# A change to a kernel

A Trainium2 kernel in raw Bass. Each change is traced through the code before it is run; then its result is given, and at the end why.

## The inputs

The reference program's inputs, by name, type and shape:

~~~text
x: float32 [8, 128, 256]
fside_S2_0: float32 [128]
ctx_2048: float32 [8, 128, 256]
mask_SxS2_bc0: bool [128, 128]
mask_BxS2_bk0: bool [8, 128]
L0_attn_Wq: float32 [256, 256]
L0_attn_Wk: float32 [256, 256]
L0_attn_Wv: float32 [256, 256]
L0_attn_Wo: float32 [256, 256]
L0_attn_bo: float32 [256]
L0_xattn_k: float32 [16, 256]
L0_ffn_shared_w1: float32 [2, 256, 176]
L0_ffn_shared_b1: float32 [2, 176]
L0_ffn_shared_w2: float32 [2, 176, 256]
L0_ffn_shared_b2: float32 [2, 256]
L0_ffn_routed_w1: float32 [16, 256, 176]
L0_ffn_routed_b1: float32 [16, 176]
L0_ffn_routed_w2: float32 [16, 176, 256]
L0_ffn_routed_b2: float32 [16, 256]
L0_ffn_centroids: float32 [16, 256]
L0_ffn_bias: float32 [16]
L1_attn_Wq: float32 [256, 256]
L1_attn_bq: float32 [256]
L1_attn_Wk: float32 [256, 256]
L1_attn_bk: float32 [256]
L1_attn_Wv: float32 [256, 256]
L1_attn_bv: float32 [256]
L1_attn_Wo: float32 [256, 256]
L1_attn_bo: float32 [256]
L1_xattn_Wq: float32 [256, 256]
L1_xattn_bq: float32 [256]
L1_xattn_Wk: float32 [64, 256]
L1_xattn_bk: float32 [64]
L1_xattn_Wv: float32 [64, 256]
L1_xattn_bv: float32 [64]
L1_xattn_Wo: float32 [256, 256]
L1_xattn_bo: float32 [256]
L1_ffn_router_w: float32 [32, 256]
L1_ffn_e_bias: float32 [32]
L1_ffn_W_gate: float32 [32, 256, 128]
L1_ffn_W_up: float32 [32, 256, 128]
L1_ffn_W_down: float32 [32, 128, 256]
L1_ffn_shared_gate: float32 [256, 256]
L1_ffn_shared_up: float32 [256, 256]
L1_ffn_shared_down: float32 [256, 256]
~~~

## The kernel

This version passes the check below. Parts that the changes do not touch are left out, as marked.

~~~python
from contextlib import ExitStack
import concourse.bass as bass
from concourse import mybir
from concourse.alu_op_type import AluOpType as ALU
ACT = mybir.ActivationFunctionType
AX = mybir.AxisListType
F32 = mybir.dt.float32
BF16 = mybir.dt.bfloat16
F16 = mybir.dt.float16
U8 = mybir.dt.uint8
U16 = mybir.dt.uint16
P = 128
B = 8
D = 256
DC = D // P
T = B * P
EPS = 1e-5
NEG = -1.0e30
FAR = -3.0e38
HF = 512
NH = T // HF
CH, CI = 16, 8
NS, NR, FF, KR = 2, 16, 176, 4
# ... lines 24 to 27 left out
GROUP = 32
E1, I1, NG1, TKG, K1 = 32, 128, 8, 3, 4
CAP = -(-5 * T // (4 * E1))
SLOTS = E1 * CAP
SC = SLOTS // P
SCALE1 = 2.5
ESPAN = [(0, 11), (11, 22), (22, 32)]
WRING = 16
NSMALL = 157 + NB0 + 2 * DC * 64
NMASK = B * P + P
def decoder_kernel(nc, A, out):
    ctx = ExitStack()
    with ctx:
        def sb(name, shape, dt=F32):
            return ctx.enter_context(nc.sbuf_tensor(name, shape, dt))
        sems = {}
        def S(name):
            if name not in sems:
                sems[name] = ctx.enter_context(nc.semaphore(name))
            return sems[name]
        X = sb("X", [P, B, D])
        xn = sb("xn", [P, B, D])
        xnT = sb("xnT", [P, DC, T])
        CT = sb("CT", [P, B, D])
        ctxT = sb("ctxT", [P, DC, T])
        wr0 = sb("wr0", [P, 2064])
        VX = sb("VX", [P, B, 64])
        WTs = [sb(f"WT{i}", [P, 4, DC, D]) for i in range(2)]
# ... lines 56 to 60 left out
        before = sb("before", [P, P], BF16)
# ... lines 62 to 85 left out
        EW = R1[:, 0:WRING * 3 * D].rearrange("p (e w) -> p e w", e=WRING)
        R2 = sb("R2", [P, 16384])
        def four_parts(t):
            return t.bitcast(F16).rearrange("p (s c t) -> p s c t", s=4, c=DC)
# ... lines 90 to 92 left out
        QS = R2[:, 4096:8192].bitcast(F16).rearrange("p (g t) -> p g t", g=8)
# ... lines 94 to 99 left out
        VC = VCz[:, 16:2064].rearrange("p (b h e) -> p b h e", b=B, h=8)
# ... lines 101 to 133 left out
        rs0 = R2[:, o + 1600:o + 1600 + B * 16].rearrange("p (b e) -> p b e", b=B)
        Pm = R2[:, 0:B * SLOTS // 2].bitcast(F16).rearrange("p (b s) -> p b s", b=B)
        PmT = R2[:, 5120:5120 + SC * T // 2].bitcast(F16).rearrange("p (k t) -> p k t", k=SC)
        Xp = R2[:, 10240:10240 + 2 * SLOTS].bitcast(F16).rearrange("p (n c s) -> p n c s", n=2, c=DC)
        yT = R2[:, 12800:12800 + 2 * SLOTS].rearrange("p (c s) -> p c s", c=DC)
        Y2 = R2[:, 0:SC * D].bitcast(F16).rearrange("p (n k d) -> p n k d", n=2, k=SC)
        w3 = R2[:, 15360:15360 + B * 48].bitcast(F16).rearrange("p (b e) -> p b e", b=B)
        slot_of = R2[:, 15744:15744 + SC * E1].rearrange("p (k e) -> p k e", k=SC)
        wslot = R2[:, 16064:16064 + SC]
        rs1 = wr0[:, 0:256].rearrange("p (b e) -> p b e", b=B)
        sb1 = wr0[:, 256:512].rearrange("p (b e) -> p b e", b=B)
        mk1 = wr0[:, 512:512 + B * 36].rearrange("p (b e) -> p b e", b=B)
# ... lines 146 to 154 left out
        VP = sb("VP", [P, 4096])
        VS = VP[:, :].rearrange("p (b h e) -> p b h e", b=B, h=16)
        Pb = VP[:, 0:2048].rearrange("p (a h k) -> p a h k", a=2, h=8)
        PT = VP[:, 2048:4096].rearrange("p (a k) -> p a k", a=4)
# ... lines 159 to 170 left out
        gact = ctxT[:, 0, :].rearrange("p (n t) -> p n t", n=2)
        uact = ctxT[:, 1, :].rearrange("p (n t) -> p n t", n=2)
        hs = CT[:, :, :].rearrange("p b d -> p (b d)").rearrange("p (c t) -> p c t", c=DC)
        esig = xnT[:, 0, 0:640].rearrange("p (n s) -> p n s", n=4)
        ef = xnT[:, 1, 0:640].rearrange("p (n s) -> p n s", n=4)
        eh = xnT[:, 0, 640:960].bitcast(F16).rearrange("p (n a s) -> p n a s", n=2, a=2)
        def two_experts(t):
            return t[:, 0:2 * 3 * D].bitcast(F16).rearrange("p (e a w) -> p e a w", e=2, a=2)
        EW16 = [two_experts(t_) for t_ in (
            xn[:, :, :].rearrange("p b d -> p (b d)"),
            WTs[0][:, :, :, :].rearrange("p a c d -> p (a c d)"),
            ctxT[:, :, :].rearrange("p c t -> p (c t)"),
            Pb[:, :, :, :].rearrange("p a h k -> p (a h k)"),
            wr0,
            PT[:, :, :].rearrange("p a k -> p (a k)"))]
        PS = ctx.enter_context(nc.psum_tensor("PS", [P, 8, 512], F32))
        def bank(i, n=512, parts=P):
            return PS[0:parts, i, 0:n]
        qk_scr = [nc.dram_tensor(f"qk_scr{i}", (4, D, T), F16, kind="Internal").ap() for i in range(3)]
        SELF0 = dict(n="a0", pair=pair0, LM=LMs, H=16, dv=16, upb=2, wt=0, sc=0.25, qb=0, vb=None, ob=0, KS=KSa)
        SELF1 = dict(n="a1", pair=pair1, LM=LMs, H=16, dv=16, upb=2, wt=1, sc=0.25, qb=1, vb=1, ob=2, KS=KSb)
        CROSS = dict(n="ax", LM=LMs, H=32, dv=8, upb=4, wt=0, sc=float(8.0 ** -0.5), qb=2, vb=3, ob=4, KS=KSx)
        ATTENTIONS = [SELF0, SELF1, CROSS]
        def past(c, event):
            total = 0
            for a in ATTENTIONS[:ATTENTIONS.index(c)]:
                units = a["upb"] * B
                total += {"qk_ps": 2 * 4, "qk_hi": 2 * 4, "qk": 2 * 4, "stacked": 16 * 12, "parked": 16 * 4,
                          "s": units, "st": units, "pv": units, "nT": units, "t1": units, "att": units,
                          "lm": 2 * units, "mx": 2 * units, "exp": 2 * units}.get(event, B)
            return total
        def unit_heads(c, u):
            if c is CROSS:
                gh, rp = divmod(u % 4, 2)
                return [(4 * (4 * gh + j) + 2 * rp + k, 32 * (2 * rp + k), 24, 4 * gh + j)
                        for k in range(2) for j in range(4)]
            return [(8 * (u % 2) + 2 * j + k, 64 * k, 48, 4 * (u % 2) + j) for k in range(2) for j in range(4)]
        def mask_of(c, b):
            return xmask[:, b, :] if c is CROSS else causal[:, :]
        def kv_head(c, h):
            return h // 4 if c["n"] == "ax" else h
        def turned(stage, b):
            if stage in (1, 4, 5):
                return PS[:, 5, 256:512]
            return bank((2 if stage == 3 and b < 4 else {0: 6, 2: 4, 3: 6}[stage]) + b % 2, 256)
        GE = 4
        NGR = E1 // GE
        GS = GE * CAP
        block = ctx.enter_context(nc.Block())
        @block.sync
        def _(sp):
            def load(dst, src, sem, **kw):
                sp.dma_start(dst, src, **kw).then_inc(S(sem), 16)
            for b in range(B):
                load(X[:, b, :], A["x"][:, b, :], f"x_loaded{b}")
            load(ctxT[:, :, :], A["ctxT"], "ctxT_loaded")
            def stack_rows(scr, to, parts, c, half, sem):
                dv = c["dv"]
                tiles = 4 if c is CROSS else 2
                pitch = P // tiles
                ts = slice(half * HF, (half + 1) * HF)
                for tile in range(tiles):
                    for term, part in enumerate(parts):
                        row = pitch * tile + dv * term
                        if to is KSx:
                            src = scr[part, 0:64, ts].rearrange("(g d) t -> d g t", g=8)
                        else:
                            src = scr[part, :, ts].rearrange("(g s d) t -> s d g t", g=8, s=tiles)[tile]
                        sp.dma_start(to[row:row + dv, :, ts], src).then_inc(S(sem), 16)
            def stack(c):
                scr = qk_scr[ATTENTIONS.index(c)]
                for half in range(NH):
                    ts = slice(half * HF, (half + 1) * HF)
                    sp.wait_ge(S("att_qk_hi"), past(c, "qk_hi") + 4 * (half + 1))
                    sp.wait_ge(S("att_qk"), past(c, "qk") + 4 * (half + 1))
                    for part in range(4):
                        sp.dma_start(scr[part, :, ts].rearrange("(c p) t -> p c t", p=P),
                                     c["pair"][:, part, :, ts]).then_inc(S(f"att_parked{half}"), 16)
                    sp.wait_ge(S(f"att_parked{half}"), past(c, "parked") + 64)
                    stack_rows(scr, QS, (0, 0, 1), c, half, f"att_stacked{half}")
                    stack_rows(scr, c["KS"], (2, 3, 2), c, half, f"att_stacked{half}")
# ... lines 252 to 255 left out
            load(WTs[1][:, :, :, :], A["wt_a1"], "w_a1")
            sp.wait_ge(S("att_st"), 2 * B)
            load(W1[:, :, :], A["w1"], "w_e0")
            load(W2[:, :, :], A["w2"], "w_e0")
            load(b2cat[:, :], A["b2"], "b_e0")
            load(m8[:, :], A["masks"], "b_ax")
            sp.wait_ge(S("kx_lo"), NH)
            for part in range(2):
                sp.dma_start(qk_scr[2][2 + part, 0:64, :], kx[:, part, :]).then_inc(S("kx_parked"), 16)
            sp.wait_ge(S("att_proj"), B)
            load(WTs[0][:, :, :, :], A["wt_ax"], "w_ax")
            stack(SELF1)
            sp.wait_ge(S("w16_hi"), 2 * NH * NB0)
            sp.wait_ge(S("w16_lo"), 2 * NH * NB0)
            sp.wait_ge(S("kx_parked"), 32)
            for half in range(NH):
                stack_rows(qk_scr[2], KSx, (2, 3, 2), CROSS, half, f"kx_stacked{half}")
            def expert(e):
                sl = e % WRING
                load(EW[:, sl, :], A["experts"][:, e, :], f"ew{sl // GE}")
            for e in range(10):
                expert(e)
            for half in range(NH):
                ts = slice(half * HF, (half + 1) * HF)
                sp.wait_ge(S("qx_hi"), 2 * (half + 1))
                sp.wait_ge(S("qx_lo"), 2 * (half + 1))
                for part in range(2):
                    sp.dma_start(qk_scr[2][part, :, ts].rearrange("(c p) t -> p c t", p=P),
                                 qx[:, part, :, ts]).then_inc(S(f"qx_parked{half}"), 16)
                sp.wait_ge(S(f"qx_parked{half}"), 32)
                sp.wait_ge(S("att_st"), past(CROSS, "st") - B * (1 - half))
                stack_rows(qk_scr[2], QS, (0, 0, 1), CROSS, half, f"qx_stacked{half}")
            sp.wait_ge(S("att_proj"), 2 * B)
            load(WTs[1][:, :, :, :], A["wt_s1"], "w_s1")
            sp.wait_ge(S("att_st"), past(CROSS, "st") + 4 * B)
            for e in range(10, E1):
                if e >= WRING and e % GE == 0:
                    sp.wait_ge(S("cwA_lo"), (e - WRING) // GE + 1)
                    sp.wait_ge(S("cwB_lo"), (e - WRING) // GE + 1)
                expert(e)
            for b in range(B):
                sp.wait_ge(S("x_updated"), 5 * B + b + 1)
                sp.dma_start(out[:, b, :], X[:, b, :]).then_inc(S("stored"), 16)
            sp.wait_ge(S("stored"), 16 * B)
        @block.gpsimd
        def _(pool):
            chain = [0]
            def link(ins):
                chain[0] += 1
                ins.then_inc(S("pool_chain"), 1)
                pool.wait_ge(S("pool_chain"), chain[0])
            g = nc.gpsimd
            link(g.memset(mhalf[:, :], -0.5))
            def rstd_of(stage, b, n=1):
                pool.wait_ge(S("var_ready"), stage * B + b + n)
                link(g.tensor_scalar(veps[:, b:b + n], mv[:, b:b + n, 1], EPS, None, ALU.add))
                g.tensor_tensor(rstd[:, b:b + n], veps[:, b:b + n], mhalf[:, :].broadcast_to([P, n]),
                                ALU.pow).then_inc(S("rstd"), n)
            def band(t, v, lo, hi, pattern, mult=1, fill0=1.0):
                link(g.memset(v, 1.0))
                link(g.affine_select(out=v, in_=v, compare_op=ALU.is_ge, fill=0.0, base=lo,
                                     pattern=pattern, channel_multiplier=mult))
                return g.affine_select(out=v, in_=v, compare_op=ALU.is_ge, fill=0.0, base=hi,
                                       pattern=[[-s, n] for s, n in pattern], channel_multiplier=-mult)
# ... lines 320 to 322 left out
            def add_row(c, stage, b):
                pool.wait_ge(S("rows"), 16)
                pool.wait_ge(S("ln_done"), stage * B + b + 1)
                g.tensor_tensor(X[:, b, :], X[:, b, :], bbc[:, c["ob"], :], ALU.add).then_inc(S("x_biased"), 1)
            def spreads(c, stage, then=None):
                upb = c["upb"]
                U = upb * B
# ... lines 330 to 390 left out
            def flat(b):
                pool.wait_ge(S("ln_done"), 2 * B + b + 1)
                g.tensor_tensor(X[:, b, :], X[:, b, :], xn[:, b, :], ALU.add).then_inc(S("x_flat"), 1)
# ... lines 394 to 402 left out
            for i in range(NH * NB0):
                blk = i % NB0
                m = P if blk < NB0 - 1 else LAST0
                pool.wait_ge(S("w16_hi"), 2 * i + 2)
                g.tensor_tensor(w1s[:, i % 4, 1, :, 0:m], W1[:, :, blk * P:blk * P + m], w1s[:, i % 4, 0, :, 0:m],
                                ALU.subtract).then_inc(S("w16_lo"), 1)
                g.tensor_tensor(w2s[0:m, i % 4, 1, :], W2[0:m, blk, :], w2s[0:m, i % 4, 0, :],
                                ALU.subtract).then_inc(S("w16_lo"), 1)
                if i == NB0 + 2:
                    rstd_of(3, 0, 4)
# ... lines 413 to 416 left out
            spreads(CROSS, 4)
            pool.wait_ge(S("att_proj"), 3 * B)
            band(slot_of, slot_of, 0, CAP - 1, [[P, SC], [-CAP, E1]]).then_inc(S("slot_of"), 1)
            for b in range(B):
                pool.wait_ge(S("xs_hi"), b + 1)
                g.tensor_tensor(xs[1][:, b, :], xn[:, b, :], xs[0][:, b, :], ALU.subtract).then_inc(S("xs_lo"), 1)
            for j in range(NH * DC):
                half, ic = divmod(j, DC)
                pool.wait_ge(S("s_up"), j + 1)
                g.tensor_tensor(hs[:, ic, half * HF:(half + 1) * HF], gact[:, j % 2, :], uact[:, j % 2, :],
                                ALU.mult).then_inc(S("hs"), 1)
            for gr in range(NGR):
                pool.wait_ge(S("cwB_hi"), gr + 1)
                w = EW16[2 * (gr % 3) + 1]
                e = GE * gr % WRING + 2
                g.tensor_tensor(w[:, :, 1, :], EW[:, e:e + 2, :], w[:, :, 0, :], ALU.subtract).then_inc(S("cwB_lo"), 1)
        @block.scalar
        def _(act):
            s = nc.scalar
            chain = [0]
            def link(ins):
                chain[0] += 1
                ins.then_inc(S("act_chain"), 1)
                act.wait_ge(S("act_chain"), chain[0])
            def xnt(stage, b):
                act.wait_ge(S("xnT_ps"), stage * B + b + 1)
                s.activation(xnT[:, :, b * P:(b + 1) * P], turned(stage, b).rearrange("p (c t) -> p c t", c=DC),
                             ACT.Copy).then_inc(S("xnT_ready"), 1)
            def prepare(c, stage):
                act.wait_ge(S("small"), 16)
                i = 0
                for half in range(NH):
                    for b in range(4 * half, 4 * half + 4):
                        xnt(stage, b)
                    for w in range(2):
                        for cc in range(DC):
                            i += 1
                            act.wait_ge(S("att_qk_ps"), past(c, "qk_ps") + i)
                            s.activation(c["pair"][:, 2 * w, cc, half * HF:(half + 1) * HF], bank(2 * w + cc), ACT.Identity,
                                         bias=bcol[:, c["qb"], 2 * w + cc:2 * w + cc + 1]).then_inc(S("att_qk_hi"), 1)
            def cross_keys():
                for half in range(NH):
                    act.wait_ge(S("kx_ps"), half + 1)
                    s.activation(kx[:, 0, half * HF:(half + 1) * HF], bank(6 + half, parts=64), ACT.Identity,
                                 bias=bcol[0:64, 2, 2:3]).then_inc(S("kx_hi"), 1)
            def cross_queries(half):
                for cc in range(DC):
                    act.wait_ge(S("qx_ps"), DC * half + cc + 1)
                    s.activation(qx[:, 0, cc, half * HF:(half + 1) * HF], bank(2 * half + cc), ACT.Identity,
                                 bias=bcol[:, 2, cc:cc + 1]).then_inc(S("qx_hi"), 1)
            def attention(c, stage):
                n, H, dv, upb = c["n"], c["H"], c["dv"], c["upb"]
                cross = n == "ax"
                U = upb * B
# ... lines 471 to 524 left out
            def block_high(i):
                blk = i % NB0
                m = P if blk < NB0 - 1 else LAST0
                if i >= 4:
                    act.wait_ge(S("down0"), i - 3)
                s.activation(w1s[:, i % 4, 0, :, 0:m], W1[:, :, blk * P:blk * P + m], ACT.Copy).then_inc(S("w16_hi"), 1)
                s.activation(w2s[0:m, i % 4, 0, :], W2[0:m, blk, :], ACT.Copy).then_inc(S("w16_hi"), 1)
# ... lines 532 to 547 left out
            act.wait_ge(S("score1_ps"), 1)
            s.activation(rs1, bank(2, B * E1).rearrange("p (b e) -> p b e", b=B), ACT.Sigmoid).then_inc(S("score1"), 1)
            for b in range(B):
                s.activation(xs[0][:, b, :], xn[:, b, :], ACT.Copy).then_inc(S("xs_hi"), 1)
            def shared(j):
                act.wait_ge(S("s_ps"), j + 1)
                if j >= 2:
                    act.wait_ge(S("hs"), j - 1)
                s.activation(gact[:, j % 2, :], bank(4 + 2 * (j % 2)), ACT.Silu).then_inc(S("s_gate"), 1)
                s.activation(uact[:, j % 2, :], bank(5 + 2 * (j % 2)), ACT.Copy).then_inc(S("s_up"), 1)
            def high_parts(gr):
                act.wait_ge(S(f"ew{gr % 4}"), 16 * GE * (gr // 4 + 1))
                if gr == 0:
                    act.wait_ge(S("xs_lo"), B)
                elif gr == 1:
                    act.wait_ge(S("hs"), NH * DC)
                elif gr == 2:
                    act.wait_ge(S("wslot"), 2)
                else:
                    act.wait_ge(S("y_ps"), gr - 2)
                e = GE * gr % WRING
                s.activation(EW16[2 * (gr % 3)][:, :, 0, :], EW[:, e:e + 2, :], ACT.Copy).then_inc(S("cwA_hi"), 1)
            for j in range(NH * DC):
                shared(j)
            high_parts(0)
            high_parts(1)
            act.wait_ge(S("gather_ps"), 1)
            for k, (e0, e1) in enumerate(ESPAN):
                for dc in range(DC):
                    s.activation(Xp[:, 0, dc, e0 * CAP:e1 * CAP], bank(2 * k + dc, (e1 - e0) * CAP),
                                 ACT.Copy).then_inc(S("Xp_hi"), 1)
            for gr in range(NGR):
                act.wait_ge(S("eup_ps"), gr + 1)
                s.activation(esig[:, gr % 4, :], bank(gr % 2, GS), ACT.Silu).then_inc(S("esig"), 1)
                for k in ([gr] if gr < NGR - 1 else range(gr, SC)):
                    act.wait_ge(S("PmT_ps"), k + 1)
                    s.activation(PmT[:, k, :], PS[:, 6 + k % 2, :].bitcast(F16), ACT.Copy).then_inc(S("PmT"), 1)
                if gr + 2 < NGR:
                    high_parts(gr + 2)
            for k in range(SC):
                act.wait_ge(S("Y_ps"), k + 1)
                s.activation(Y2[:, 0, k, :], bank(4 + k % 4, D), ACT.Copy,
                             scale=wslot[:, k:k + 1]).then_inc(S("y_hi"), 1)
        @block.vector
        def _(dve):
            v = nc.vector
            chain = [0]
            def link(ins):
                chain[0] += 1
                ins.then_inc(S("dve_chain"), 1)
                dve.wait_ge(S("dve_chain"), chain[0])
            def variance(b):
                link(v.bn_stats(stats[:, b, :], X[:, b, :]))
                v.bn_aggr(mv[:, b, :], stats[:, b, :]).then_inc(S("var_ready"), 1)
            def add_to_x(b, src):
                x = X[:, b, :]
                v.tensor_tensor(x, x, src, ALU.add).then_inc(S("x_updated"), 1)
            def update(b, stage, src):
                add_to_x(b, src)
                if stage < 5:
                    dve.wait_ge(S("x_updated"), stage * B + b + 1)
                    variance(b)
            def normalise(stage, b):
                dve.wait_ge(S("rstd"), stage * B + b + 1)
                v.tensor_scalar(xn[:, b, :], X[:, b, :], mv[:, b, 0:1], rstd[:, b:b + 1], ALU.subtract,
                                ALU.mult).then_inc(S("ln_done"), 1)
# ... lines 614 to 648 left out
            def cross_keys():
                for half in range(NH):
                    ts = slice(half * HF, (half + 1) * HF)
                    dve.wait_ge(S("kx_hi"), half + 1)
                    v.scalar_tensor_tensor(kx[:, 1, ts], bank(6 + half, parts=64), bcol[0:64, 2, 2:3], kx[:, 0, ts],
                                           ALU.add, ALU.subtract).then_inc(S("kx_lo"), 1)
                dve.wait_ge(S("vx_ps"), 1)
                v.tensor_tensor(VX[:, :, :], bank(3).rearrange("p (b e) -> p b e", b=B),
                                bbc[:, 3, 0:64].unsqueeze(1).broadcast_to([P, B, 64]), ALU.add).then_inc(S("vx"), 1)
            def cross_values():
                link(v.memset(VCz, 0.0))
                v.memset(VC[:, :, :, 8:16], 1.0).then_inc(S("vc"), 1)
                dve.wait_ge(S("vx"), 1)
                v.tensor_copy(VC[:, :, :, 0:8], VX[:, :, :].rearrange("p b (h e) -> p b h e", h=8)).then_inc(S("vc"), 1)
                dve.wait_ge(S("b_ax"), 16)
                link(v.tensor_tensor(xmask[:, :, :], mk8[:, :, :],
                                     mq8[:, :].unsqueeze(1).broadcast_to([P, B, P]), ALU.max))
                v.tensor_scalar(xmask[:, :, :], xmask[:, :, :], NEG, None, ALU.mult).then_inc(S("xmask"), 1)
            def cross_queries(half):
                for cc in range(DC):
                    dve.wait_ge(S("qx_hi"), DC * half + cc + 1)
                    v.scalar_tensor_tensor(qx[:, 1, cc, half * HF:(half + 1) * HF], bank(2 * half + cc),
                                           bcol[:, 2, cc:cc + 1], qx[:, 0, cc, half * HF:(half + 1) * HF],
                                           ALU.add, ALU.subtract).then_inc(S("qx_lo"), 1)
            def attention(c, stage):
                n, H, dv, upb = c["n"], c["H"], c["dv"], c["upb"]
                cross = n == "ax"
                U = upb * B
# ... lines 677 to 726 left out
            def skipped(b):
                dve.wait_ge(S("skip_ps"), b + 1)
                v.tensor_tensor(wb[:, b, :], CT[:, b, :], bank(4 + b % 2, 256), ALU.mult).then_inc(S("wb_ready"), 1)
# ... lines 730 to 852 left out
            for part in range(3):
                link(v.tensor_copy(w3[:, :, part * E1:(part + 1) * E1], gt1))
                if part < 2:
                    link(v.tensor_tensor(gt1, gt1, w3[:, :, part * E1:(part + 1) * E1], ALU.subtract))
            v.memset(su1, 0.0).then_inc(S("w3"), 1)
            def split_weights(gr):
                dve.wait_ge(S(f"ew{gr % 4}"), 16 * GE * (gr // 4 + 1))
                if gr >= 3:
                    dve.wait_ge(S("y_ps"), gr - 2)
                e = GE * gr % WRING
                v.tensor_copy(EW16[2 * (gr % 3) + 1][:, :, 0, :], EW[:, e + 2:e + 4, :]).then_inc(S("cwB_hi"), 1)
                w = EW16[2 * (gr % 3)]
                dve.wait_ge(S("cwA_hi"), gr + 1)
                v.tensor_tensor(w[:, :, 1, :], EW[:, e:e + 2, :], w[:, :, 0, :], ALU.subtract).then_inc(S("cwA_lo"), 1)
            split_weights(0)
            split_weights(1)
            dve.wait_ge(S("gather_ps"), 1)
            for k, (e0, e1) in enumerate(ESPAN):
                for dc in range(DC):
                    dve.wait_ge(S("Xp_hi"), DC * k + dc + 1)
                    v.tensor_tensor(Xp[:, 1, dc, e0 * CAP:e1 * CAP], bank(2 * k + dc, (e1 - e0) * CAP),
                                    Xp[:, 0, dc, e0 * CAP:e1 * CAP], ALU.subtract).then_inc(S("Xp_lo"), 1)
            dve.wait_ge(S("slot_of"), 1)
            for hb in range(2):
                dve.wait_ge(S("wslot_ps"), hb + 1)
# ... lines 878 to 881 left out
                link(ins)
                v.tensor_reduce(wslot[:, 5 * hb:5 * hb + 5], wprod, AX.XY, ALU.add).then_inc(S("wslot"), 1)
                dve.wait_ge(S("wslot"), hb + 1)
            for gr in range(NGR):
                dve.wait_ge(S("esig"), gr + 1)
                link(v.tensor_tensor(ef[:, gr % 4, :], esig[:, gr % 4, :], PS[:, gr % 2, 256:256 + GS], ALU.mult))
                link(v.tensor_copy(eh[:, gr % 2, 0, :], ef[:, gr % 4, :]))
                v.tensor_tensor(eh[:, gr % 2, 1, :], ef[:, gr % 4, :], eh[:, gr % 2, 0, :],
                                ALU.subtract).then_inc(S("eh"), 1)
                if gr >= 1:
                    k = gr - 1
                    dve.wait_ge(S("y_ps"), k + 1)
                    v.tensor_copy(yT[:, :, k * GS:(k + 1) * GS], PS[:, 2 + k % 2, 0:2 * GS].rearrange("p (c s) -> p c s", c=DC)).then_inc(S("yT"), 1)
                if gr + 2 < NGR:
                    split_weights(gr + 2)
            k = NGR - 1
            dve.wait_ge(S("y_ps"), k + 1)
            v.tensor_copy(yT[:, :, k * GS:(k + 1) * GS], PS[:, 2 + k % 2, 0:2 * GS].rearrange("p (c s) -> p c s", c=DC)).then_inc(S("yT"), 1)
            for k in range(SC):
                dve.wait_ge(S("y_hi"), k + 1)
                v.scalar_tensor_tensor(Y2[:, 1, k, :], bank(4 + k % 4, D), wslot[:, k:k + 1],
                                       Y2[:, 0, k, :], ALU.mult, ALU.subtract).then_inc(S("y_lo"), 1)
            for b in range(B):
                dve.wait_ge(S("e1_out"), b + 1)
                update(b, 5, bank(b % 4, 256))
        @block.tensor
        def _(pe):
            PRODUCTS = ((0, 0), (0, 1), (1, 0))
            def mm(o_, l, r, start, stop):
                return nc.tensor.matmul(o_, l, r, start=start, stop=stop)
            def tr(o_, i_):
                k = i_.shape[0]
                return nc.tensor.transpose(o_, i_, ident[0:k, 0:k])
            def keep_busy(n, i=7):
                w = ident[:, :].bitcast(BF16)
                for _ in range(n):
                    mm(bank(i, 256), w[:, 0:P], w, True, True)
            def xnt(stage, b):
                i = stage * B + b
                pe.wait_ge(S("ln_done"), i + 1)
                if b >= 2:
                    pe.wait_ge(S("xnT_ready"), i - 1)
                for cc in range(DC):
                    ins = tr(turned(stage, b)[:, cc * P:(cc + 1) * P], xn[:, b, cc * P:(cc + 1) * P])
                ins.then_inc(S("xnT_ps"), 1)
            def prepare(c, stage):
                WT = WTs[c["wt"]]
# ... lines 929 to 957 left out
            def cross_keys():
                pe.wait_ge(S("x_updated"), 2 * B)
                for half in range(NH):
                    for dc in range(DC):
                        ins = mm(bank(6 + half, parts=64), wkv[:, 0, dc, :], ctxT[:, dc, half * HF:(half + 1) * HF], dc == 0, dc == 1)
                    ins.then_inc(S("kx_ps"), 1)
                for b in range(B):
                    for dc in range(DC):
                        ins = mm(PS[:, 3, b * 64:(b + 1) * 64], ctxT[:, dc, b * P:(b + 1) * P], wkv[:, 1, dc, :], dc == 0, dc == 1)
                ins.then_inc(S("vx_ps"), 1)
            def cross_queries(half):
                pe.wait_ge(S("w_ax"), 16)
                pe.wait_ge(S("xnT_ready"), 4 * B + 4 * (half + 1))
                for cc in range(DC):
                    for dc in range(DC):
                        ins = mm(bank(2 * half + cc), WTs[0][:, 0, dc, cc * P:(cc + 1) * P],
                                 xnT[:, dc, half * HF:(half + 1) * HF], dc == 0, dc == 1)
                    ins.then_inc(S("qx_ps"), 1)
            def attention(c, stage):
                n, H, dv, upb = c["n"], c["H"], c["dv"], c["upb"]
                cross = n == "ax"
                WT = WTs[c["wt"]]
# ... lines 980 to 993 left out
                def scores(u):
                    ts = slice(u // upb * P, (u // upb + 1) * P)
                    for j in range(4):
                        for k in range(2):
                            _, row, rows, idx = unit_heads(c, u)[4 * k + j]
                            ins = mm(PS[:, k, j * P:(j + 1) * P], QS[row:row + rows, idx, ts],
                                     c["KS"][row:row + rows, idx, ts], False, j == 3)
                    ins.then_inc(S("att_s"), 1)
                def less_max(u):
                    for k in range(2):
                        i = 2 * u + k
                        pe.wait_ge(S("att_lm"), past(c, "lm") + i + 1)
                        if i >= 3:
                            pe.wait_ge(S("att_exp"), past(c, "exp") + i - 2)
                        for j in range(4):
                            mm(PS[:, 2 + i % 3, j * P:(j + 1) * P],
                               c["LM"][:, u % 3, 4 * k + j, :], negidb[:, :], j == 0, False)
                def scores_by_key(u):
                    ts = slice(u // upb * P, (u // upb + 1) * P)
                    for j in range(4):
                        for k in range(2):
                            _, row, rows, idx = unit_heads(c, u)[4 * k + j]
                            ins = mm(PS[:, 2 + (2 * u + k) % 3, j * P:(j + 1) * P], c["KS"][row:row + rows, idx, ts],
                                     QS[row:row + rows, idx, ts], False, j == 3)
                    ins.then_inc(S("att_st"), 1)
# ... lines 1019 to 1032 left out
                U = upb * B
# ... lines 1034 to 1188 left out
            WT = WTs[1]
# ... lines 1190 to 1216 left out
            ins.then_inc(S("gather_ps"), 1)
            pe.wait_ge(S("w3"), 1)
            for k in range(SC):
                for b in range(B):
                    ins = mm(PS[:, 6 + k // 5, k % 5 * 96:(k % 5 + 1) * 96], Pm[:, b, k * P:(k + 1) * P], w3[:, b, :],
                             b == 0, b == B - 1)
                if k % 5 == 4:
                    ins.then_inc(S("wslot_ps"), 1)
            def turn_onehots(k):
                if k < 2:
                    pe.wait_ge(S("wslot"), k + 1)
                else:
                    pe.wait_ge(S("PmT"), k - 1)
                o_ = PS[:, 6 + k % 2, :].bitcast(F16)
                for b in range(B):
                    ins = nc.tensor.transpose(o_[:, b * P:(b + 1) * P], Pm[:, b, k * P:(k + 1) * P], identh[:, :])
                ins.then_inc(S("PmT_ps"), 1)
            def expert_up(gr):
                pe.wait_ge(S("cwA_lo"), gr + 1)
                pe.wait_ge(S("cwB_lo"), gr + 1)
                if gr >= 2:
                    pe.wait_ge(S("eh"), gr - 1)
                for q in range(GE):
                    e = GE * gr + q
                    W = EW16[2 * (gr % 3) + q // 2][:, q % 2]
                    for w in range(2):
                        for dc in range(DC):
                            for pw, px in PRODUCTS:
                                ins = mm(PS[:, gr % 2, 256 * w + q * CAP:256 * w + (q + 1) * CAP],
                                         W[:, pw, w * D + dc * P:w * D + (dc + 1) * P],
                                         Xp[:, px, dc, e * CAP:(e + 1) * CAP], dc == 0 and pw + px == 0, dc == 1 and pw == 1)
                ins.then_inc(S("eup_ps"), 1)
            def expert_down(gr):
                pe.wait_ge(S("eh"), gr + 1)
                if gr >= 2:
                    pe.wait_ge(S("yT"), gr - 1)
                for q in range(GE):
                    W = EW16[2 * (gr % 3) + q // 2][:, q % 2]
                    for dc in range(DC):
                        for pw, ph in PRODUCTS:
                            ins = mm(PS[:, 2 + gr % 2, dc * GS + q * CAP:dc * GS + (q + 1) * CAP],
                                     W[:, pw, 2 * D + dc * P:2 * D + (dc + 1) * P],
                                     eh[:, gr % 2, ph, q * CAP:(q + 1) * CAP], pw + ph == 0, pw == 1)
                ins.then_inc(S("y_ps"), 1)
            pe.wait_ge(S("Xp_hi"), 2 * len(ESPAN))
            pe.wait_ge(S("Xp_lo"), 2 * len(ESPAN))
            expert_up(0)
            for gr in range(NGR):
                if gr + 1 < NGR:
                    expert_up(gr + 1)
                for k in ([gr] if gr < NGR - 1 else range(gr, SC)):
                    turn_onehots(k)
                expert_down(gr)
            pe.wait_ge(S("yT"), NGR)
            pe.wait_ge(S("PmT"), SC)
            for k in range(SC):
                if k >= 4:
                    pe.wait_ge(S("y_lo"), k - 3)
                for dc in range(DC):
                    ins = tr(PS[:, 4 + k % 4, dc * P:(dc + 1) * P], yT[:, dc, k * P:(k + 1) * P])
                ins.then_inc(S("Y_ps"), 1)
            pe.wait_ge(S("hs"), NH * DC)
            for b in range(B):
                if b >= 4:
# ... lines 1281 to 1284 left out
                for k in range(SC):
                    for part in range(2):
                        if b == 0:
                            pe.wait_ge(S(("y_hi", "y_lo")[part]), k + 1)
                        ins = mm(o_, PmT[:, k, b * P:(b + 1) * P], Y2[:, part, k, :], False, k == SC - 1 and part == 1)
                ins.then_inc(S("e1_out"), 1)
def lay_out(a):
    import numpy as np
    def wt(*ws):
        t = np.zeros((P, len(ws), DC, D), np.float32)
        for k, w in enumerate(ws):
            t[:, k, :, 0:w.shape[0]] = w.T.reshape(DC, P, w.shape[0]).transpose(1, 0, 2)
        return t
    def by_rows(w):
        return w.T.reshape(DC, P, -1).transpose(1, 0, 2)
    def attn(n):
        return wt(a[f"{n}_Wq"], a[f"{n}_Wk"], a[f"{n}_Wv"], a[f"{n}_Wo"])
# ... lines 1302 to 1336 left out
        ctxT=a["ctx_2048"].reshape(T, DC, P).transpose(2, 1, 0),
# ... lines 1338 to 1346 left out
def kernel(**inputs):
# ... lines 1348 to 1353 left out
    for name, a in lay_out({k: _np.asarray(v) for k, v in inputs.items()}).items():
        a = _np.ascontiguousarray(a)
        arrays[f"in_{name}_dram"] = a
        args[name] = nc.dram_tensor(f"in_{name}_dram", a.shape, _mybir.dt.from_np(a.dtype), kind="ExternalInput").ap()
    out = nc.dram_tensor("out_0_dram", (P, B, D), _mybir.dt.float32, kind="ExternalOutput").ap()
# ... lines 1359 to 1362 left out
~~~

## The check

Each version is built for the chip and then run in the instruction-level simulator with its race detector on. The run must end, and the outputs must be finite and agree with the reference within bounds. A version can fail by a data race, a semaphore race, a deadlock, NaN or inf, wrong values, a read of memory that it has not written, or a refusal by the build. The simulator fills memory that was never written with NaN and refuses most reads of bytes that still belong to an earlier tile.

## Change 1, to the kernel above

~~~diff
--- before.py
+++ after.py
@@ -134,12 +134,12 @@
         rs0 = R2[:, o + 1600:o + 1600 + B * 16].rearrange("p (b e) -> p b e", b=B)
         Pm = R2[:, 0:B * SLOTS // 2].bitcast(F16).rearrange("p (b s) -> p b s", b=B)
         PmT = R2[:, 5120:5120 + SC * T // 2].bitcast(F16).rearrange("p (k t) -> p k t", k=SC)
-        Xp = R2[:, 10240:10240 + 2 * SLOTS].bitcast(F16).rearrange("p (n c s) -> p n c s", n=2, c=DC)
-        yT = R2[:, 12800:12800 + 2 * SLOTS].rearrange("p (c s) -> p c s", c=DC)
+        Xp = R2[:, 10240:10240 + DC * (SLOTS + 24)].rearrange("p (c s) -> p c s", c=DC)
+        Yd = R2[:, 12848:12848 + SC * D].rearrange("p (k d) -> p k d", k=SC)
         Y2 = R2[:, 0:SC * D].bitcast(F16).rearrange("p (n k d) -> p n k d", n=2, k=SC)
-        w3 = R2[:, 15360:15360 + B * 48].bitcast(F16).rearrange("p (b e) -> p b e", b=B)
-        slot_of = R2[:, 15744:15744 + SC * E1].rearrange("p (k e) -> p k e", k=SC)
-        wslot = R2[:, 16064:16064 + SC]
+        w3 = R2[:, 15408:15408 + B * 48].bitcast(F16).rearrange("p (b e) -> p b e", b=B)
+        slot_of = R2[:, 15792:15792 + SC * E1].rearrange("p (k e) -> p k e", k=SC)
+        wslot = R2[:, 16112:16112 + SC]
         rs1 = wr0[:, 0:256].rearrange("p (b e) -> p b e", b=B)
         sb1 = wr0[:, 256:512].rearrange("p (b e) -> p b e", b=B)
         mk1 = wr0[:, 512:512 + B * 36].rearrange("p (b e) -> p b e", b=B)
@@ -171,18 +171,10 @@
         gact = ctxT[:, 0, :].rearrange("p (n t) -> p n t", n=2)
         uact = ctxT[:, 1, :].rearrange("p (n t) -> p n t", n=2)
         hs = CT[:, :, :].rearrange("p b d -> p (b d)").rearrange("p (c t) -> p c t", c=DC)
-        esig = xnT[:, 0, 0:640].rearrange("p (n s) -> p n s", n=4)
-        ef = xnT[:, 1, 0:640].rearrange("p (n s) -> p n s", n=4)
-        eh = xnT[:, 0, 640:960].bitcast(F16).rearrange("p (n a s) -> p n a s", n=2, a=2)
-        def two_experts(t):
-            return t[:, 0:2 * 3 * D].bitcast(F16).rearrange("p (e a w) -> p e a w", e=2, a=2)
-        EW16 = [two_experts(t_) for t_ in (
-            xn[:, :, :].rearrange("p b d -> p (b d)"),
-            WTs[0][:, :, :, :].rearrange("p a c d -> p (a c d)"),
-            ctxT[:, :, :].rearrange("p c t -> p (c t)"),
-            Pb[:, :, :, :].rearrange("p a h k -> p (a h k)"),
-            wr0,
-            PT[:, :, :].rearrange("p a k -> p (a k)"))]
+        esig = xnT[:, 0, 0:512].rearrange("p (n a i) -> p n a i", n=2, a=2)
+        eh = xnT[:, 0, 512:1024].rearrange("p (n a i) -> p n a i", n=2, a=2)
+        ehT = xnT[:, 1, 0:512].rearrange("p (n a s) -> p n a s", n=2, a=2)
+        Yp = WTs[0][:, :, :, :].rearrange("p a c d -> p (a c d)").rearrange("p (n a d) -> p n a d", n=4, a=2)
         PS = ctx.enter_context(nc.psum_tensor("PS", [P, 8, 512], F32))
         def bank(i, n=512, parts=P):
             return PS[0:parts, i, 0:n]
@@ -213,6 +205,9 @@
             if stage in (1, 4, 5):
                 return PS[:, 5, 256:512]
             return bank((2 if stage == 3 and b < 4 else {0: 6, 2: 4, 3: 6}[stage]) + b % 2, 256)
+        PIECES = [(e, r, 128 * k, min(CAP - r, 128 * (k + 1) - CAP * e - r), k)
+                  for e in range(E1) for k in range(SC) for r in [max(0, 128 * k - CAP * e)]
+                  if r < CAP and 128 * (k + 1) > CAP * e]
         GE = 4
         NGR = E1 // GE
         GS = GE * CAP
@@ -270,6 +265,13 @@
             sp.wait_ge(S("kx_parked"), 32)
             for half in range(NH):
                 stack_rows(qk_scr[2], KSx, (2, 3, 2), CROSS, half, f"kx_stacked{half}")
+            def dense_rows(gr):
+                sp.wait_ge(S("yp"), gr + 1)
+                for e, r, first, n, k in PIECES:
+                    if e // GE == gr:
+                        row = CAP * e + r - first
+                        sp.dma_start(Yd[row:row + n, k, :],
+                                     Yp[64 * (e % 2) + r:64 * (e % 2) + r + n, gr % 4, e % GE // 2, :]).then_inc(S(f"yd{k}"), 16)
             def expert(e):
                 sl = e % WRING
                 load(EW[:, sl, :], A["experts"][:, e, :], f"ew{sl // GE}")
@@ -290,9 +292,13 @@
             sp.wait_ge(S("att_st"), past(CROSS, "st") + 4 * B)
             for e in range(10, E1):
                 if e >= WRING and e % GE == 0:
-                    sp.wait_ge(S("cwA_lo"), (e - WRING) // GE + 1)
-                    sp.wait_ge(S("cwB_lo"), (e - WRING) // GE + 1)
+                    gr = (e - WRING) // GE
+                    sp.wait_ge(S("y_ps"), gr + 1)
+                    if gr:
+                        dense_rows(gr - 1)
                 expert(e)
+            for gr in range((E1 - WRING) // GE - 1, NGR):
+                dense_rows(gr)
             for b in range(B):
                 sp.wait_ge(S("x_updated"), 5 * B + b + 1)
                 sp.dma_start(out[:, b, :], X[:, b, :]).then_inc(S("stored"), 16)
@@ -425,11 +431,6 @@
                 pool.wait_ge(S("s_up"), j + 1)
                 g.tensor_tensor(hs[:, ic, half * HF:(half + 1) * HF], gact[:, j % 2, :], uact[:, j % 2, :],
                                 ALU.mult).then_inc(S("hs"), 1)
-            for gr in range(NGR):
-                pool.wait_ge(S("cwB_hi"), gr + 1)
-                w = EW16[2 * (gr % 3) + 1]
-                e = GE * gr % WRING + 2
-                g.tensor_tensor(w[:, :, 1, :], EW[:, e:e + 2, :], w[:, :, 0, :], ALU.subtract).then_inc(S("cwB_lo"), 1)
         @block.scalar
         def _(act):
             s = nc.scalar
@@ -555,38 +556,29 @@
                     act.wait_ge(S("hs"), j - 1)
                 s.activation(gact[:, j % 2, :], bank(4 + 2 * (j % 2)), ACT.Silu).then_inc(S("s_gate"), 1)
                 s.activation(uact[:, j % 2, :], bank(5 + 2 * (j % 2)), ACT.Copy).then_inc(S("s_up"), 1)
-            def high_parts(gr):
-                act.wait_ge(S(f"ew{gr % 4}"), 16 * GE * (gr // 4 + 1))
-                if gr == 0:
-                    act.wait_ge(S("xs_lo"), B)
-                elif gr == 1:
-                    act.wait_ge(S("hs"), NH * DC)
-                elif gr == 2:
-                    act.wait_ge(S("wslot"), 2)
-                else:
-                    act.wait_ge(S("y_ps"), gr - 2)
-                e = GE * gr % WRING
-                s.activation(EW16[2 * (gr % 3)][:, :, 0, :], EW[:, e:e + 2, :], ACT.Copy).then_inc(S("cwA_hi"), 1)
             for j in range(NH * DC):
                 shared(j)
-            high_parts(0)
-            high_parts(1)
             act.wait_ge(S("gather_ps"), 1)
             for k, (e0, e1) in enumerate(ESPAN):
-                for dc in range(DC):
-                    s.activation(Xp[:, 0, dc, e0 * CAP:e1 * CAP], bank(2 * k + dc, (e1 - e0) * CAP),
-                                 ACT.Copy).then_inc(S("Xp_hi"), 1)
+                s.activation(Xp[:, 0, e0 * CAP:e1 * CAP], bank(2 * k, (e1 - e0) * CAP), ACT.Copy).then_inc(S("Xp0"), 1)
+            def onehots(k):
+                act.wait_ge(S("PmT_ps"), k + 1)
+                s.activation(PmT[:, k, :], PS[:, 6 + k % 2, :].bitcast(F16), ACT.Copy).then_inc(S("PmT"), 1)
             for gr in range(NGR):
                 act.wait_ge(S("eup_ps"), gr + 1)
-                s.activation(esig[:, gr % 4, :], bank(gr % 2, GS), ACT.Silu).then_inc(S("esig"), 1)
-                for k in ([gr] if gr < NGR - 1 else range(gr, SC)):
-                    act.wait_ge(S("PmT_ps"), k + 1)
-                    s.activation(PmT[:, k, :], PS[:, 6 + k % 2, :].bitcast(F16), ACT.Copy).then_inc(S("PmT"), 1)
-                if gr + 2 < NGR:
-                    high_parts(gr + 2)
+                if gr >= 2:
+                    act.wait_ge(S("eh"), gr - 1)
+                s.activation(esig[:, gr % 2], bank(gr % 2).rearrange("p (a w) -> p a w", a=2)[:, :, 0:I1],
+                             ACT.Silu).then_inc(S("esig"), 1)
+                onehots(gr)
+                act.wait_ge(S("ehT_ps"), gr + 1)
+                s.activation(ehT[:, gr % 2], bank(2 + gr % 2, 256).rearrange("p (a s) -> p a s", a=2),
+                             ACT.Copy).then_inc(S("ehT"), 1)
+            for k in range(NGR, SC):
+                onehots(k)
             for k in range(SC):
-                act.wait_ge(S("Y_ps"), k + 1)
-                s.activation(Y2[:, 0, k, :], bank(4 + k % 4, D), ACT.Copy,
+                act.wait_ge(S(f"yd{k}"), 16 * sum(p_[4] == k for p_ in PIECES))
+                s.activation(Y2[:, 0, k, :], Yd[:, k, :], ACT.Copy,
                              scale=wslot[:, k:k + 1]).then_inc(S("y_hi"), 1)
         @block.vector
         def _(dve):
@@ -855,23 +847,10 @@
                 if part < 2:
                     link(v.tensor_tensor(gt1, gt1, w3[:, :, part * E1:(part + 1) * E1], ALU.subtract))
             v.memset(su1, 0.0).then_inc(S("w3"), 1)
-            def split_weights(gr):
-                dve.wait_ge(S(f"ew{gr % 4}"), 16 * GE * (gr // 4 + 1))
-                if gr >= 3:
-                    dve.wait_ge(S("y_ps"), gr - 2)
-                e = GE * gr % WRING
-                v.tensor_copy(EW16[2 * (gr % 3) + 1][:, :, 0, :], EW[:, e + 2:e + 4, :]).then_inc(S("cwB_hi"), 1)
-                w = EW16[2 * (gr % 3)]
-                dve.wait_ge(S("cwA_hi"), gr + 1)
-                v.tensor_tensor(w[:, :, 1, :], EW[:, e:e + 2, :], w[:, :, 0, :], ALU.subtract).then_inc(S("cwA_lo"), 1)
-            split_weights(0)
-            split_weights(1)
+            link(v.memset(Xp[:, :, SLOTS:SLOTS + 24], 0.0))
             dve.wait_ge(S("gather_ps"), 1)
             for k, (e0, e1) in enumerate(ESPAN):
-                for dc in range(DC):
-                    dve.wait_ge(S("Xp_hi"), DC * k + dc + 1)
-                    v.tensor_tensor(Xp[:, 1, dc, e0 * CAP:e1 * CAP], bank(2 * k + dc, (e1 - e0) * CAP),
-                                    Xp[:, 0, dc, e0 * CAP:e1 * CAP], ALU.subtract).then_inc(S("Xp_lo"), 1)
+                v.tensor_copy(Xp[:, 1, e0 * CAP:e1 * CAP], bank(2 * k + 1, (e1 - e0) * CAP)).then_inc(S("Xp1"), 1)
             dve.wait_ge(S("slot_of"), 1)
             for hb in range(2):
                 dve.wait_ge(S("wslot_ps"), hb + 1)
@@ -882,24 +861,24 @@
                 link(ins)
                 v.tensor_reduce(wslot[:, 5 * hb:5 * hb + 5], wprod, AX.XY, ALU.add).then_inc(S("wslot"), 1)
                 dve.wait_ge(S("wslot"), hb + 1)
+            def rows_of(gr):
+                dve.wait_ge(S("y_ps"), gr + 1)
+                if gr >= 4:
+                    for k in sorted({p_[4] for p_ in PIECES if p_[0] // GE == gr - 4}):
+                        dve.wait_ge(S(f"yd{k}"), 16 * sum(p_[4] == k and p_[0] // GE <= gr - 4 for p_ in PIECES))
+                v.tensor_copy(Yp[:, gr % 4], bank(4 + gr % 2).rearrange("p (a d) -> p a d", a=2)).then_inc(S("yp"), 1)
             for gr in range(NGR):
                 dve.wait_ge(S("esig"), gr + 1)
-                link(v.tensor_tensor(ef[:, gr % 4, :], esig[:, gr % 4, :], PS[:, gr % 2, 256:256 + GS], ALU.mult))
-                link(v.tensor_copy(eh[:, gr % 2, 0, :], ef[:, gr % 4, :]))
-                v.tensor_tensor(eh[:, gr % 2, 1, :], ef[:, gr % 4, :], eh[:, gr % 2, 0, :],
-                                ALU.subtract).then_inc(S("eh"), 1)
+                if gr >= 2:
+                    dve.wait_ge(S("ehT_ps"), gr - 1)
+                v.tensor_tensor(eh[:, gr % 2], esig[:, gr % 2],
+                                bank(gr % 2).rearrange("p (a w) -> p a w", a=2)[:, :, I1:2 * I1], ALU.mult).then_inc(S("eh"), 1)
                 if gr >= 1:
-                    k = gr - 1
-                    dve.wait_ge(S("y_ps"), k + 1)
-                    v.tensor_copy(yT[:, :, k * GS:(k + 1) * GS], PS[:, 2 + k % 2, 0:2 * GS].rearrange("p (c s) -> p c s", c=DC)).then_inc(S("yT"), 1)
-                if gr + 2 < NGR:
-                    split_weights(gr + 2)
-            k = NGR - 1
-            dve.wait_ge(S("y_ps"), k + 1)
-            v.tensor_copy(yT[:, :, k * GS:(k + 1) * GS], PS[:, 2 + k % 2, 0:2 * GS].rearrange("p (c s) -> p c s", c=DC)).then_inc(S("yT"), 1)
+                    rows_of(gr - 1)
+            rows_of(NGR - 1)
             for k in range(SC):
                 dve.wait_ge(S("y_hi"), k + 1)
-                v.scalar_tensor_tensor(Y2[:, 1, k, :], bank(4 + k % 4, D), wslot[:, k:k + 1],
+                v.scalar_tensor_tensor(Y2[:, 1, k, :], Yd[:, k, :], wslot[:, k:k + 1],
                                        Y2[:, 0, k, :], ALU.mult, ALU.subtract).then_inc(S("y_lo"), 1)
             for b in range(B):
                 dve.wait_ge(S("e1_out"), b + 1)
@@ -1232,49 +1211,47 @@
                     ins = nc.tensor.transpose(o_[:, b * P:(b + 1) * P], Pm[:, b, k * P:(k + 1) * P], identh[:, :])
                 ins.then_inc(S("PmT_ps"), 1)
             def expert_up(gr):
-                pe.wait_ge(S("cwA_lo"), gr + 1)
-                pe.wait_ge(S("cwB_lo"), gr + 1)
+                pe.wait_ge(S(f"ew{gr % 4}"), 16 * GE * (gr // 4 + 1))
                 if gr >= 2:
                     pe.wait_ge(S("eh"), gr - 1)
-                for q in range(GE):
-                    e = GE * gr + q
-                    W = EW16[2 * (gr % 3) + q // 2][:, q % 2]
-                    for w in range(2):
-                        for dc in range(DC):
-                            for pw, px in PRODUCTS:
-                                ins = mm(PS[:, gr % 2, 256 * w + q * CAP:256 * w + (q + 1) * CAP],
-                                         W[:, pw, w * D + dc * P:w * D + (dc + 1) * P],
-                                         Xp[:, px, dc, e * CAP:(e + 1) * CAP], dc == 0 and pw + px == 0, dc == 1 and pw == 1)
+                for a in range(2):
+                    for dc in range(DC):
+                        for c in range(2):
+                            e = GE * gr + 2 * a + c
+                            w = EW[:, e % WRING, 0:2 * D].rearrange("p (w c i) -> p w c i", w=2, c=DC)[:, :, dc, :]
+                            ins = mm(PS[64 * c:64 * c + 64, gr % 2, a * 256:(a + 1) * 256], Xp[:, dc, e * CAP:e * CAP + 64],
+                                     w, dc == 0, dc == 1)
                 ins.then_inc(S("eup_ps"), 1)
-            def expert_down(gr):
+            def turn_hidden(gr):
                 pe.wait_ge(S("eh"), gr + 1)
                 if gr >= 2:
-                    pe.wait_ge(S("yT"), gr - 1)
-                for q in range(GE):
-                    W = EW16[2 * (gr % 3) + q // 2][:, q % 2]
-                    for dc in range(DC):
-                        for pw, ph in PRODUCTS:
-                            ins = mm(PS[:, 2 + gr % 2, dc * GS + q * CAP:dc * GS + (q + 1) * CAP],
-                                     W[:, pw, 2 * D + dc * P:2 * D + (dc + 1) * P],
-                                     eh[:, gr % 2, ph, q * CAP:(q + 1) * CAP], pw + ph == 0, pw == 1)
+                    pe.wait_ge(S("ehT"), gr - 1)
+                for a in range(2):
+                    ins = tr(PS[:, 2 + gr % 2, a * P:(a + 1) * P], eh[:, gr % 2, a, :])
+                ins.then_inc(S("ehT_ps"), 1)
+            def expert_down(gr):
+                pe.wait_ge(S("ehT"), gr + 1)
+                if gr >= 2:
+                    pe.wait_ge(S("yp"), gr - 1)
+                for a in range(2):
+                    for c in range(2):
+                        e = GE * gr + 2 * a + c
+                        ins = mm(PS[64 * c:64 * c + 64, 4 + gr % 2, a * D:(a + 1) * D], ehT[:, gr % 2, a, 64 * c:64 * c + 64],
+                                 EW[:, e % WRING, 2 * D:3 * D], True, True)
                 ins.then_inc(S("y_ps"), 1)
-            pe.wait_ge(S("Xp_hi"), 2 * len(ESPAN))
-            pe.wait_ge(S("Xp_lo"), 2 * len(ESPAN))
+            pe.wait_ge(S("Xp0"), len(ESPAN))
+            pe.wait_ge(S("Xp1"), len(ESPAN))
             expert_up(0)
             for gr in range(NGR):
                 if gr + 1 < NGR:
                     expert_up(gr + 1)
-                for k in ([gr] if gr < NGR - 1 else range(gr, SC)):
-                    turn_onehots(k)
+                turn_hidden(gr)
+                turn_onehots(gr)
                 expert_down(gr)
-            pe.wait_ge(S("yT"), NGR)
+            for k in range(NGR, SC):
+                turn_onehots(k)
+            pe.wait_ge(S("yp"), NGR)
             pe.wait_ge(S("PmT"), SC)
-            for k in range(SC):
-                if k >= 4:
-                    pe.wait_ge(S("y_lo"), k - 3)
-                for dc in range(DC):
-                    ins = tr(PS[:, 4 + k % 4, dc * P:(dc + 1) * P], yT[:, dc, k * P:(k + 1) * P])
-                ins.then_inc(S("Y_ps"), 1)
             pe.wait_ge(S("hs"), NH * DC)
             for b in range(B):
                 if b >= 4:
~~~

### Trace

1. The hunks, in order.
 - Layout: `Xp` becomes fp32 `[P, 2, 1304]`, `Yd` replaces `yT`, and `w3`, `slot_of`, `wslot` move up by 48 words.
 - Work buffers: `esig`, `eh`, `ehT` lie in `xnT`, `Yp` lies in `WTs[0]`, and `EW16` goes.
 - `PIECES` cuts the experts' rows at the 128-row tiles.
 - SP: `dense_rows` moves `Yp` to `Yd`, counting on `yd{k}`. The ring wait becomes `y_ps`.
 - Pool: the weight-splitting loop goes.
 - ACT: `high_parts` goes, and `Xp0`, `onehots`, `ehT` and `yd{k}` waits come in.
 - DVE: `split_weights` goes, and a pad memset, `Xp1`, `rows_of` and `yp` come in.
 - PE: fp32 experts in pairs on 64 rows, `turn_hidden`, banks 0/1, 2/3 and 4/5. The `Y_ps` transposes go.

2. Layout. CAP = 5120/128 = 40, SLOTS = 1280, SC = 10, NGR = 8, GS = 160. `Xp` is 10240 to 12848, `Yd` to 15408, `w3` to 15792, `slot_of` to 16112, `wslot` to 16122, under 16384. `PmT` ends at 10240. The named views do not overlap there. Other aliases of R2 are in left-out lines. Whether the pad memset, which now precedes the `gather_ps` wait, meets one of them cannot be read here.

3. `Xp` coverage. Expert 31 reads columns 1240 to 1304. Who writes 1280 to 1304? `link(v.memset(Xp[:, :, SLOTS:SLOTS + 24], 0.0))`, which DVE waits for before any `Xp1` increment. PE waits for `Xp1` at 3 and `Xp0` at 3. The other columns come from the three spans of each plane. All bytes are written.

4. Up-projection. The stationary operand is `[128, 64]`, the moving one `[128, 2, 128]`, so the output is 64 x 256 fp32 in half a bank, at partition 0 or 64. Could `start` destroy a partial sum? The order is a, dc, c: a = 0 finishes both dc before a = 1 starts, and c = 0 and c = 1 lie in different quadrants. The Trainium skill's PSUM page says that the clearing covers the bank on the written quadrants only. Nothing open is cleared. The weight view `(w c i)` matches the old `w * D + dc * P` index.

5. Banks 0 and 1. `expert_up(2)` waits for `eh` at 1, and `eh` follows DVE's product, which itself follows ACT's `esig`. Both readers are done. All 128 rows are written, by the two 64-row outputs. The first trips overwrite gather banks, after `Xp0` and `Xp1`.

6. `eh` and `ehT`. ACT overwrites `esig[:, 0]` at gr = 2 after `eh` is 1. DVE overwrites `eh[:, 0]` at gr = 2 after `ehT_ps` is 1. ACT overwrites `ehT[:, 0]` at gr = 2 after `ehT_ps` is 3; `turn_hidden(2)` follows `expert_down(1)` and `expert_down(0)` on PE, where matmuls complete in program order, as the tensor-engine page states. Bank 2 is rewritten at gr = 2 after `ehT` is 1. These are closed.

7. Down-projection. `ehT[:, n, a, 64c:64c+64]` is hidden by slot, and `EW[..., 2D:3D]` is hidden by 256, giving rows by slot. Bank 4 is reused at gr = 2 after `yp` is 1, which is `rows_of(0)`. The shapes fit.

8. Weight ring. Expert 16 loads after `y_ps` is 1, so both readers of slots 0 to 3 are done, and the `ew0` wait at 64 was met before its second round was issued. The counts 64 and 128 are whole-round totals.

9. Deadlock? SP for e = 20 waits for `y_ps` 2 and `yp` 1; e = 28 waits for `y_ps` 4 and `yp` 3. `expert_up(7)` is issued in PE's trip 6, after down(5). `rows_of(4)` comes in DVE trip 5 and needs group 0's copies, already issued before expert 20's load. `rows_of(7)` needs group 3's, issued after load 31 and `yp` 4. On ACT, `onehots(gr)` precedes `ehT(gr)`, while PE issues hidden, one-hots, down. No cycle appears.

10. `Y2` overlays `Pm`. The removed `Y_ps` wait also kept the last one-hot reads ahead. ACT runs `onehots(8)` and `onehots(9)` first, and the latter waits for `PmT_ps` at 10, so every transpose has read `Pm`. DVE's half follows `y_hi`. Closed.

11. `PIECES` by hand. Expert 3 covers slots 120 to 160: tile 0 gets r = 0, n = 8; tile 1 gets r = 8, n = 32, row 0. Expert 6, slots 240 to 280, gives 16 to tile 1 and 24 to tile 2. Destinations are disjoint, and the source row `64 * (e % 2) + r` matches the down output.

12. The `yd{k}` counts. Tile 1 takes one piece from group 0 (expert 3) and three from group 1 (experts 4, 5, 6), total 64. `rows_of(4)` overwrites `Yp[:, 0]` after `yd0` at 64 and `yd1` at 16. May group 1 already be incrementing `yd1` then? `dense_rows(1)` is issued after `yp` is 2 and `y_ps` is 3, in SP's pass for expert 24. Nothing on SP waits for `yd1` to reach 16 first; DVE's wait at 16 holds back only `rows_of(4)` and what follows it, and `yp` 2 was given by `rows_of(1)` long before.

13. So up to four DMAs may be in flight on `yd1`, and DVE asks for 16. Does the SP queue order settle it? The DMA page says that completion is not FIFO per issuing engine, and that with two DMAs in flight on one semaphore a partial count can be filled by the later one's early increments; for HWDGE, 16 − k arrives at once. Experts 4, 5 and 6 can thus increment `yd1` before expert 3's copy has ended.

14. The same at `rows_of(5)`: tile 2 has two pieces of group 1 and two of group 2, and the wait asks for 32 of 64. Group 2's copies need `yp` 3 only. ACT's own waits use full totals, 64 for tile 1, and are sound. The partial wait on `yd2` is not.

15. Weighing. Shapes, banks, the `Pm` overlay and the ring close. What remains is the wait on `yd2` at 32, which increments of group 1 or of group 2 can meet with no order between them. It is structural, not dependent on data. The unseen R2 aliases are a smaller doubt. The forecast is a semaphore race at the `yd` waits in `rows_of`.

Verdict before the run: it fails with a semaphore race (chance of passing: 14 in 100).

### Result

The version failed with a semaphore race.

~~~text
SemaphoreRace: DVE (I-4023) waits for semaphore $146 yd2 >= 32, which can be met by SP (I-254) (incremented it to 16), SP (I-255) (incremented it to 32) and also by SP (I-262) (incremented it to 48), SP (I-263) (incremented it to 64): on hardware the wait may pass after either.
~~~

## Trying a fix

Step 14 found this: DVE's `yd2` wait at 32 in `rows_of(5)` can be met by group 1's copies (I-254, I-255) or group 2's (I-262, I-263). Each group needs its own semaphore, waited for in full.

~~~diff
--- before.py
+++ after.py
@@ -272,5 +272,5 @@
                         row = CAP * e + r - first
                         sp.dma_start(Yd[row:row + n, k, :],
-                                     Yp[64 * (e % 2) + r:64 * (e % 2) + r + n, gr % 4, e % GE // 2, :]).then_inc(S(f"yd{k}"), 16)
+                                     Yp[64 * (e % 2) + r:64 * (e % 2) + r + n, gr % 4, e % GE // 2, :]).then_inc(S(f"yd{gr}"), 16)
             def expert(e):
                 sl = e % WRING
@@ -578,5 +578,6 @@
                 onehots(k)
             for k in range(SC):
-                act.wait_ge(S(f"yd{k}"), 16 * sum(p_[4] == k for p_ in PIECES))
+                for gr in sorted({p_[0] // GE for p_ in PIECES if p_[4] == k}):
+                    act.wait_ge(S(f"yd{gr}"), 16 * sum(p_[0] // GE == gr for p_ in PIECES))
                 s.activation(Y2[:, 0, k, :], Yd[:, k, :], ACT.Copy,
                              scale=wslot[:, k:k + 1]).then_inc(S("y_hi"), 1)
@@ -865,6 +866,5 @@
                 dve.wait_ge(S("y_ps"), gr + 1)
                 if gr >= 4:
-                    for k in sorted({p_[4] for p_ in PIECES if p_[0] // GE == gr - 4}):
-                        dve.wait_ge(S(f"yd{k}"), 16 * sum(p_[4] == k and p_[0] // GE <= gr - 4 for p_ in PIECES))
+                    dve.wait_ge(S(f"yd{gr - 4}"), 16 * sum(p_[0] // GE == gr - 4 for p_ in PIECES))
                 v.tensor_copy(Yp[:, gr % 4], bank(4 + gr % 2).rearrange("p (a d) -> p a d", a=2)).then_inc(S("yp"), 1)
             for gr in range(NGR):
~~~

Each `yd{gr}` receives only its group's copies, and both DVE and ACT wait for that group's whole total, 80 for group 0, so no other increment can stand in. Eight semaphores replace ten. ACT waits for every group that touches its tile, and all are issued without needing `y_hi`, so no cycle arises. The remaining risk is a fault hidden behind the first, above all the early pad memset over an unseen alias of `R2`. Chance of passing: 80 in 100.

The patched version passed the check.

The run confirms that the per-group counts clear the reported race and expose no second fault; the version was not run on a chip. The patch cures the fault: DVE waits for the same copies as intended before, now at a full total. ACT now waits for more than it reads: for tile 1 it also waits for group 1's copies to tile 2. A semaphore per group is one way, not the only one as the try says: issuing a later group's copies only after the counted increments, or after the wait, would satisfy the rule too. `yd1` was changed with `yd2`, not tested alone.

## Why change 1 failed

The deciding rule is that an uncounted increment is safe when it is ordered after the wait, or after the increments that the wait counted. SP's waits on `y_ps` and `yp` before `dense_rows` give neither order. The Trainium skill's DMA page gives the chip's ground: completion is not FIFO per issuing engine.

Before the change these lines had no DMA: DVE copied PSUM straight into `yT`, and PE waited for `yT`.

Change 1 was not run on a chip.

The trace in hindsight. The forecast was right. Steps 12 to 14 decided it; step 14 has the reported wait. Step 13 put `yd1` at 16 first, while the message names `yd2`; why the checker did not name `yd1` is not shown.

Step 14 is false in "Group 2's copies need `yp` 3 only": SP also waits for `y_ps` at 4 before `dense_rows(2)`, as step 9 says. The conclusion stands.

Step 2 left aliases of R2 open on left-out lines. The patched version keeps that layout and the early pad memset and passes, so the checker found no fault there.

To carry over. When DMAs of several groups increment one semaphore, check each wait for less than its final total: later increments cannot stand in where they are ordered after that wait, or after the increments it counted. Here a semaphore per group, waited for at its full total, decides it.
